# Windowed causal attention followed by a mixture-of-experts layer, both normalised

A Trainium2 kernel in raw Bass, and a series of changes to it. Each change is traced through the code, then its result is given.

The tensor, scalar, vector, Pool and sync engines each run their own program, attention is laid out over numbered slots, eight slots per batch, and semaphore counts are what order one engine against another. Queries and keys are projected into `misc` banks, split into three bf16 parts and stacked; a first pass of `scores` gives the vector engine row maxima in `take_maxima`, and a second pass, `turned_scores`, gives the scalar engine the scores with the maxima subtracted. `exponentials` fills `probs[g]`, the Pool engine zeroes the positions outside the causal window in `mask_probs`, and `weigh_values` multiplies by the values into `o_bank`. The output is projected, added to the input rows and normalised, then routed through gated experts whose shares are added into `x1` and normalised again. PSUM banks are reused between these stages, so many waits guard a bank and not only a value.

## The inputs

The reference program's inputs, by name, type and shape:

~~~text
L0_attn_x: float32 [8, 256, 128]
L0_attn_w_qkv: float32 [384, 128]
L0_attn_w_out: float32 [128, 128]
L0_ffn_router_w: float32 [128, 8]
L0_ffn_w_in: float32 [8, 128, 128]
L0_ffn_b_in: float32 [8, 128]
L0_ffn_w_out: float32 [8, 128, 128]
L0_ffn_b_out: float32 [8, 128]
~~~

## The kernel

This version passes the check below. Parts that the changes do not touch are left out, as marked.

~~~python
import concourse.bass as bass
from concourse import mybir
from contextlib import ExitStack
F32 = mybir.dt.float32
F32R = mybir.dt.float32r
BF16 = mybir.dt.bfloat16
ALU = mybir.AluOpType
ACT = mybir.ActivationFunctionType
X_AXIS = mybir.AxisListType.X
P = 128
B = 8
T = 256
E = 128
H = 16
D = E // H
NX = 8
PARTS = 3
PRODUCTS = ((0, 1), (0, 0), (0, 2), (1, 0), (1, 1), (2, 0))
ROWS = len(PRODUCTS) * D
KROWS = ROWS + PARTS
GB = 32
PAIRS = H // 2
QUADS = H // 4
TILES = B * T // P
CH = 512
CT = CH // P
NCH = B * T // CH
VW = 32
SCALE = 1.0 / float(D) ** 0.5
EPS = 1e-5
LOAD_WARM_UP = 8
MASKED = -(2.0 ** 100)
TWO_BF16_ONES = 1.0019378662109375
STACKS = 4
PICKED = 4
TURN_MAX, VALUES, S2, PV = 8, 12, 11, 15
COPY_O, TURN_O, TURN_ATTN, PROJECT_OUT, TURN_X1, LOGITS = 22, 23, 25, 26, 30, 31
PROJECT_QK, STACK = -14, -8
LAST_S1, LAST_S2 = 8 * B - 1, 8 * B - 1 + S2
SCORE_JOBS = {0: (False, 0), 1: (True, 0), 2: (True, 2), 4: (False, 4), 5: (True, 4), 6: (True, 6)}
JOBS = 2 * len(SCORE_JOBS)
FIRST_TWICE = LAST_S1 + 2 - S2 + (LAST_S1 - S2) % 2
def batch_at(slot, offset):
    b, r = divmod(slot - offset, 8)
    return b if r == 0 and 0 <= b < B else None
def pair_at(slot):
    n = slot - S2
    return divmod(n, PAIRS) if 0 <= n < B * PAIRS else None
def quad_at(slot):
    n, r = divmod(slot - PV, 2)
    return divmod(n, QUADS) if r == 0 and 0 <= n < B * QUADS else None
def jobs_at(slot):
    b, r = divmod(slot, 8)
    if b >= B or r not in SCORE_JOBS:
        return None
    second, pair = SCORE_JOBS[r]
    return b, second, pair, b * JOBS + 2 * list(SCORE_JOBS).index(r)
def attention_moe(nc, x_t, x, wqkv_t, wout_t, router_w, w_in, b_in_t, w_out, b_out, out):
    scratch = nc.dram_tensor("scratch", [2, 2, ROWS, 2, PAIRS * T], BF16, kind="Internal").ap()
    with ExitStack() as ctx:
        def sb(name, shape, dt=F32):
            return ctx.enter_context(nc.sbuf_tensor(name, shape, dt))
        def sem(name):
            return ctx.enter_context(nc.semaphore(name))
        score_banks = ctx.enter_context(nc.psum_tensor("score_banks", [P, 3, 512], F32))
        score_bank = [score_banks[:, i, :] for i in range(3)]
        st = ctx.enter_context(nc.psum_tensor("st", [P, 2, 512], F32))
        o_bank = ctx.enter_context(nc.psum_tensor("o_bank", [P, 512], F32))
        misc = [ctx.enter_context(nc.psum_tensor(f"misc{i}", [P, 512], F32)) for i in range(2)]
        hid_bank = [score_bank[2], score_bank[0]]
        y_bank = [score_bank[1], st[:, 0, :], st[:, 1, :], o_bank[:, :]]
        gate_bank, bias_bank = misc
        ident = sb("ident", [P, P])
        ident_bf = sb("ident_bf", [P, P], BF16)
        minus_bf = sb("minus_bf", [P, P], BF16)
        edges = sb("edges", [P, 3, 64], BF16)
        idle_rows = sb("idle_rows", [P, CH], BF16)
        half_power = sb("half_power", [P, CT])
        wqkv_sb = sb("wqkv_sb", [P, 3 * E])
        wout_sb = sb("wout_sb", [P, E])
        router_sb = sb("router_sb", [P, NX])
        b_in_sb = sb("b_in_sb", [P, NX])
        b_out_rows = sb("b_out_rows", [PARTS * GB, E])
        b_out_rest = sb("b_out_rest", [PARTS * GB, E])
        b_out_part = sb("b_out_part", [PARTS * GB, E], BF16)
        b_out_stack = sb("b_out_stack", [PARTS * GB, E], BF16)
        w_in_sb = sb("w_in_sb", [P, NX, P])
        w_in_hi = sb("w_in_hi", [P, NX, P], F32R)
        w_in_lo = sb("w_in_lo", [P, NX, P], F32R)
        w_out_sb = sb("w_out_sb", [P, NX, E])
        x_t_sb = sb("x_t_sb", [P, B * T])
        x_sb = sb("x_rows", [P, TILES, E])
        parts = [sb(f"parts{i}", [P, PARTS, 2, T], BF16) for i in range(2)]
        stacks = [sb(f"stack{i}", [P, 2, PAIRS, T], BF16) for i in range(STACKS)]
        qs = [stacks[i][:, 0, :, :] for i in range(STACKS)]
# ... lines 96 to 102 left out
        max_t = [sb(f"max_t{i}", [P, T], BF16) for i in range(2)]
        probs = [sb(f"probs{g}", [P, 3, 4, P]) for g in range(QUADS)]
        o_t = sb("o_t", [P, 2, T])
        inv_sum = sb("inv_sum", [P, 2, H])
# ... lines 107 to 119 left out
        row_stat = [sb(f"row_stat{i}", [P, TILES]) for i in range(6)]
        rank_w = sb("rank_w", [P, TILES, NX])
        gate = sb("gate", [P, TILES, NX])
        gate_rest = sb("gate_rest", [P, CT, NX])
        gate_parts = sb("gate_parts", [P, CT, PARTS, GB], BF16)
        gate_t = sb("gate_t", [PARTS * GB, CH], BF16)
        hid = [sb(f"hid{i}", [P, CH]) for i in range(2)]
        stats2 = sb("stats2", [P, CT, 6])
        moments2 = sb("moments2", [P, CT, 2])
        var2 = sb("var2", [P, CT])
        rstd2 = sb("rstd2", [P, CT])
        shift2 = sb("shift2", [P, CT])
        y_sb = sb("y_sb", [P, CT, E])
        qkv_w_loaded, out_w_loaded, moe_w_loaded = sem("qkv_w_loaded"), sem("out_w_loaded"), sem("moe_w_loaded")
        router_loaded = sem("router_loaded")
        first_stacked = sem("first_stacked")
        pick_zeroed, picks_ready, max_picks = sem("pick_zeroed"), sem("picks_ready"), sem("max_picks")
        picked, even_stacked, odd_stacked = sem("picked"), sem("even_stacked"), sem("odd_stacked")
        ones_late, max_room_zeroed = sem("ones_late"), sem("max_room_zeroed")
        x_t_loaded = [sem(f"x_t_loaded{i}") for i in range(5)]
        x_loaded = [sem(f"x_loaded{i}") for i in range(B // 2)]
        base_ready, consts_ready, half_ready = sem("base_ready"), sem("consts_ready"), sem("half_ready")
        idle_zeroed, ones_ready = sem("idle_zeroed"), sem("ones_ready")
        v_zeroed, v_ones = sem("v_zeroed"), sem("v_ones")
        qk_projected, v_projected = sem("qk_projected"), sem("v_projected")
        part_top, part_rest, part_mid, part_low = sem("part_top"), sem("part_rest"), sem("part_mid"), sem("part_low")
        scratch_written = [sem(f"scratch_written{i}") for i in range(2)]
        stacked = [sem(f"stacked{i}") for i in range(STACKS)]
        max_stacked = [sem(f"max_stacked{i}") for i in range(STACKS)]
        v_padded = sem("v_padded")
        scores_ready, maxima = sem("scores_ready"), sem("maxima")
        max_rested, max_split = sem("max_rested"), sem("max_split")
        max_turned, max_copied = sem("max_turned"), sem("max_copied")
        st_ready, exp_done, masked, pv_done = sem("st_ready"), sem("exp_done"), sem("masked"), sem("pv_done")
        o_copied, o_turned, sums_inverted, normed = sem("o_copied"), sem("o_turned"), sem("sums_inverted"), sem("normed")
        attn_turned, attn_copied, projected = sem("attn_turned"), sem("attn_copied"), sem("projected")
        resid_done, stats_done, moments_done = sem("resid_done"), sem("stats_done"), sem("moments_done")
# ... lines 157 to 170 left out
        def pair_banks(n):
            return score_banks[:, 0:2, :] if n >= FIRST_TWICE and n % 2 == 0 else st
        block = ctx.enter_context(nc.Block())
        EARLY, LATE = slice(0, TILES // 2), slice(TILES // 2, TILES)
        def upper_half(ap):
            return ap.bitcast(BF16)[:, :, :, :, 1::2]
        picked_columns = ident_bf[:, :].rearrange("p (d r n) -> p n r d", d=D, r=2)[:, 0:PICKED, :, :]
        def pick_places(operand, part, a):
            return pick[:, operand, part, :, :].rearrange("p n (r c) -> p n r c", r=2)[:, :, :, a * D:(a + 1) * D]
        def picking_bank(n):
            return (st[:, 0, :], st[:, 1, :], o_bank[:, :])[n % 3]
        def max_stacks_in(b):
            return b // STACKS + (b % STACKS > 0)
        def stacks_in(b):
            return b // STACKS + (b % STACKS > 0)
        def projection_bank(b):
            return misc[1] if b == 1 else misc[0]
        @block.sync
        def _(sp):
# ... lines 190 to 219 left out
            def load_columns(i):
                cols = slice(2 * i * T, (2 * i + 2) * T)
                sp.dma_start(x_t_sb[:, cols], x_t[:, cols]).then_inc(x_t_loaded[1 + i], 16)
            def load_rows(i):
                tiles = slice(4 * i, 4 * i + 4)
                sp.dma_start(x_sb[:, tiles, :], x.rearrange("(n p) e -> p n e", p=P)[:, tiles, :]).then_inc(x_loaded[i], 16)
# ... lines 226 to 233 left out
            def stack_max(b):
                sp.wait_ge(max_copied, b + 1)
                for r in range(2):
                    sp.dma_start(qs[b % STACKS][64 * r + ROWS:64 * r + KROWS, :, :],
                                 max_t[b % 2][64 * r:64 * r + PARTS * PAIRS, :]).then_inc(max_stacked[b % STACKS], 16)
# ... lines 239 to 277 left out
            for c in range(NCH):
                for half in range(2):
                    sp.wait_ge(y_normed, c * CT + 2 * half + 2)
                    at = c * CH + half * (CH // 2)
                    sp.dma_start(out[at:at + CH // 2, :].rearrange("(n p) e -> p n e", p=P),
                                 y_sb[:, 2 * half:2 * half + 2, :]).then_inc(stored[half], 16)
            for half in range(2):
                sp.wait_ge(stored[half], NCH * 16)
        @block.gpsimd
        def _(pool):
# ... lines 288 to 290 left out
            pool.memset(edges[:, 0:2, :], 0.0).then_inc(base_ready, 1)
            pool.memset(edges[:, 2, :], MASKED).then_inc(base_ready, 1)
            pool.memset(half_power[:, :], -0.5).then_inc(half_ready, 1)
            pool.wait_ge(base_ready, 5)
            for m, one in ((minus_bf, -1.0), (ident_bf, 1.0)):
                pool.affine_select(out=m[:, :], in_=m[:, :], compare_op=ALU.not_equal, fill=one, base=0,
                                   pattern=[[-1, P]], channel_multiplier=1).then_inc(consts_ready, 1)
            for lo in (0, 64):
                pool.wait_ge(consts_ready, 2 + lo // 32)
                before, after = edges[lo:lo + 64, 0, :], edges[lo:lo + 64, 1, :]
                pool.affine_select(out=before, in_=before, compare_op=ALU.is_gt, fill=MASKED, base=0,
                                   pattern=[[1, 64]], channel_multiplier=-1).then_inc(consts_ready, 1)
                pool.affine_select(out=after, in_=after, compare_op=ALU.is_ge, fill=MASKED, base=0,
                                   pattern=[[-1, 64]], channel_multiplier=1).then_inc(consts_ready, 1)
            pool.wait_ge(consts_ready, 6)
            pool.affine_select(out=ident[:, :], in_=ident[:, :], compare_op=ALU.not_equal, fill=1.0, base=0,
                               pattern=[[-1, P]], channel_multiplier=1).then_inc(consts_ready, 1)
            for par in range(2):
                pool.memset(v_sb[par][:, :, :, :], 0.0).then_inc(v_zeroed, 1)
# ... lines 310 to 318 left out
            def stack_b_out():
                pool.wait_ge(b_out_loaded, 16 * PARTS)
                pool.tensor_copy(b_out_part[:, :], b_out_rows[:, :]).then_inc(b_out_steps, 1)
                pool.wait_ge(b_out_steps, 1)
                pool.tensor_tensor(b_out_rest[:, :], b_out_rows[:, :], b_out_part[:, :], ALU.subtract).then_inc(b_out_steps, 1)
                pool.tensor_copy(b_out_stack[0:GB, :], b_out_rows[0:GB, :]).then_inc(b_out_steps, 1)
                pool.wait_ge(b_out_steps, 3)
                pool.tensor_copy(b_out_part[:, :], b_out_rest[:, :]).then_inc(b_out_steps, 1)
                pool.wait_ge(b_out_steps, 4)
                pool.tensor_copy(b_out_stack[GB:2 * GB, :], b_out_rest[GB:2 * GB, :]).then_inc(b_out_steps, 1)
                pool.wait_ge(b_out_steps, 5)
                pool.tensor_tensor(b_out_stack[2 * GB:3 * GB, :], b_out_rest[2 * GB:3 * GB, :], b_out_part[2 * GB:3 * GB, :],
                                   ALU.subtract).then_inc(b_out_steps, 1)
                pool.wait_ge(b_out_steps, 6)
            def split_gates(c):
                def block(a):
                    return gate_parts[:, :, :, a * NX:(a + 1) * NX]
                def thrice(ap):
                    return ap.unsqueeze(2).to_broadcast([P, CT, PARTS, NX])
                own = gate[:, c * CT:(c + 1) * CT, :]
                pool.wait_ge(gate_done, 1 + c // 2)
                if c:
                    pool.wait_ge(gate_turned, c)
                pool.tensor_copy(block(0), thrice(own)).then_inc(gate_split, 1)
                pool.wait_ge(gate_split, c * 4 + 1)
                pool.tensor_tensor(gate_rest[:, :, :], own, gate_parts[:, :, 0, 0:NX], ALU.subtract).then_inc(gate_split, 1)
                pool.wait_ge(gate_split, c * 4 + 2)
                pool.tensor_copy(block(1), thrice(gate_rest[:, :, :])).then_inc(gate_split, 1)
                pool.wait_ge(gate_split, c * 4 + 3)
                pool.tensor_tensor(block(2), thrice(gate_rest[:, :, :]), block(1), ALU.subtract).then_inc(gate_split, 1)
            def first_deviation(b):
                pool.wait_ge(moments_done, 2 * b + 2)
                if b:
                    pool.wait_ge(x1_done, 2 * b)
                pool.tensor_scalar(var_eps[:, :], moments[:, :, 1], EPS, None, ALU.add).then_inc(eps_added, 1)
                pool.wait_ge(eps_added, b + 1)
                pool.tensor_tensor(rstd[:, :], var_eps[:, :], half_power[:, 0:2], ALU.pow).then_inc(rstd_done, 1)
            def mask_probs(b, g):
                pool.wait_ge(exp_done, PAIRS * b + 2 * g + 2)
                own, other = probs[g][:, 0:3:2, :, :], probs[g][:, 1, :, :]
                pool.affine_select(out=own, in_=own, compare_op=ALU.is_ge, fill=0.0, base=0,
                                   pattern=[[0, 2], [0, 4], [1, P]], channel_multiplier=-1).then_inc(masked, 1)
                pool.affine_select(out=other, in_=other, compare_op=ALU.is_gt, fill=0.0, base=0,
                                   pattern=[[0, 4], [-1, P]], channel_multiplier=1).then_inc(masked, 1)
            stack_b_out()
            for i in range(2, STACKS):
                pool.memset(ks[i], 1.0).then_inc(ones_late, 1)
            pool.wait_ge(half_ready, 1)
            for slot in range(LAST_S2 + 2):
                n = quad_at(slot + PV - S2 - 2)
                if n is not None:
                    mask_probs(*n)
                b = batch_at(slot, PROJECT_OUT + 1)
                if b is not None:
                    first_deviation(b)
            pool.wait_ge(gate_pad, 1)
            split_gates(0)
            first_deviation(B - 1)
            def second_deviation(c):
                for half in range(2):
                    two = slice(2 * half, 2 * half + 2)
                    pool.wait_ge(moments2_done, c * CT + 2 * half + 2)
                    pool.tensor_scalar(var2[:, two], moments2[:, two, 1], EPS, None, ALU.add).then_inc(eps2_added, 1)
                    pool.wait_ge(eps2_added, c * 2 + half + 1)
                    pool.tensor_tensor(rstd2[:, two], var2[:, two], half_power[:, two], ALU.pow).then_inc(rstd2_done, 1)
            for c in range(NCH):
                if c + 1 < NCH:
                    split_gates(c + 1)
                second_deviation(c)
        @block.scalar
        def _(act):
            def exponentials(b, p):
                g = p // 2
                if p % 2 == 0 and b:
                    act.wait_ge(pv_done, QUADS * (b - 1) + g + 1)
                act.wait_ge(st_ready, PAIRS * b + p + 1)
                two = slice(2 * (p % 2), 2 * (p % 2) + 2)
                nc.scalar.activation(probs[g][:, :, two, :].rearrange("p k j c -> p j k c"),
                                     pair_banks(PAIRS * b + p)[:, :, 0:3 * P].rearrange("p j (k c) -> p j k c", k=3), ACT.Exp, scale=SCALE).then_inc(exp_done, 1)
            def take_top(b):
                act.wait_ge(qk_projected, b + 1)
                if b >= 2:
                    act.wait_ge(scratch_written[b % 2], 80 * (b // 2))
                nc.scalar.activation(parts[b % 2][:, 0, :, :], projection_bank(b)[:, :].rearrange("p (a t) -> p a t", a=2), ACT.Copy).then_inc(part_top, 1)
            def take_middle(b):
                act.wait_ge(part_rest, b + 1)
                nc.scalar.activation(parts[b % 2][:, 1, :, :], projection_bank(b)[:, :].rearrange("p (a t) -> p a t", a=2), ACT.Copy).then_inc(part_mid, 1)
# ... lines 406 to 412 left out
            def pad_v(b):
                act.wait_ge(v_projected, b + 1)
                if b >= 2:
                    act.wait_ge(pv_done, QUADS * (b - 1))
                else:
                    act.wait_ge(v_ones, 8)
# ... lines 419 to 423 left out
            def copy_output(b):
                act.wait_ge(pv_done, QUADS * (b + 1))
                if b:
                    act.wait_ge(o_turned, b)
                nc.scalar.activation(o_t[:, :, :], o_bank[:, :].rearrange("p (t q) -> p t q", t=2), ACT.Copy).then_inc(o_copied, 1)
            def copy_attention(b):
                act.wait_ge(attn_turned, b + 1)
                if b:
                    act.wait_ge(projected, b)
                nc.scalar.activation(attn_t[:, :], misc[0][:, 0:T], ACT.Copy).then_inc(attn_copied, 1)
# ... lines 434 to 439 left out
            def copy_logits(b):
                act.wait_ge(logits_ready, b + 1)
                nc.scalar.activation(logits[:, 2 * b:2 * b + 2, :],
                                     misc[0][:, 0:2 * NX].rearrange("p (n e) -> p n e", n=2), ACT.Copy).then_inc(logits_copied, 1)
            def route_exponentials(tiles, k):
                act.wait_ge(route_shifted, k)
                nc.scalar.activation(route[1][:, tiles, :], route[0][:, tiles, :], ACT.Exp).then_inc(route_exp, 1)
            def fill_picks():
                act.wait_ge(pick_zeroed, 1)
                act.wait_ge(consts_ready, 2)
                for a, (part, _) in enumerate(PRODUCTS):
                    nc.scalar.activation(pick_places(0, part, a), picked_columns, ACT.Copy).then_inc(picks_ready, 1)
            def take_even(n):
                act.wait_ge(picked, n + 1)
                nc.scalar.activation(stacks[0][0:ROWS, :, n, :], picking_bank(n)[0:ROWS, :].rearrange("p (o t) -> p o t", o=2), ACT.Copy).then_inc(even_stacked, 1)
# ... lines 455 to 479 left out
            def copy_gates(c):
                act.wait_ge(gate_turned, c + 1)
                if c:
                    act.wait_ge(bias_ready, c)
                nc.scalar.activation(gate_t[:, :], gate_bank[0:PARTS * GB, :].bitcast(BF16)[:, 0:CH], ACT.Copy).then_inc(gate_copied, 1)
# ... lines 485 to 523 left out
        def _(dve):
# ... lines 525 to 532 left out
            def route_shift(tiles, last):
                wide = row_stat[0][:, tiles].unsqueeze(2).to_broadcast([P, TILES // 2, NX])
                dve.wait_ge(logits_copied, last + 1)
                link(nc.vector.tensor_reduce(row_stat[0][:, tiles], logits[:, tiles, :], X_AXIS, ALU.max))
                nc.vector.tensor_tensor(route[0][:, tiles, :], logits[:, tiles, :], wide, ALU.subtract).then_inc(route_shifted, 1)
            def choose(tiles, k, stage, meanwhile=None):
                def wide(ap):
                    return ap[:, tiles].unsqueeze(2).to_broadcast([P, TILES // 2, NX])
# ... lines 541 to 563 left out
            def take_low(b):
                p = parts[b % 2]
                dve.wait_ge(part_mid, b + 1)
                nc.vector.tensor_tensor(p[:, 2, :, :], projection_bank(b)[:, :].rearrange("p (a t) -> p a t", a=2), p[:, 1, :, :],
                                        ALU.subtract).then_inc(part_low, 1)
            def take_maxima(b, second, pair, job):
# ... lines 570 to 572 left out
                for r in range(2):
                    dve.wait_ge(scores_ready, job + r + 1)
                    bank = score_bank[(job + r) % 3]
                    if second:
                        nc.vector.tensor_reduce(top[:, 1, r, pair:pair + 2], bank[:, 0:384].rearrange("p (h c) -> p h c", h=2),
                                                X_AXIS, ALU.max, negate=True).then_inc(maxima, 1)
                    else:
                        nc.vector.tensor_reduce(top[:, 0, r, pair:pair + 4], bank[:, :].rearrange("p (h c) -> p h c", h=4),
                                                X_AXIS, ALU.max, negate=True).then_inc(maxima, 1)
            def split_max(b):
                part = max_parts[b % 2]
# ... lines 584 to 603 left out
            def first_residual(b):
                dve.wait_ge(projected, b + 1)
                dve.wait_ge(x_loaded[b // 2], 16)
                if b:
                    dve.wait_ge(x1_done, 2 * b)
                nc.vector.tensor_tensor(resid[:, :, :], misc[1][:, 0:T].rearrange("p (n e) -> p n e", n=2),
                                        x_sb[:, 2 * b:2 * b + 2, :], ALU.add).then_inc(resid_done, 1)
            def first_stats(b):
                dve.wait_ge(resid_done, b + 1)
                for n in range(2):
                    nc.vector.bn_stats(stats[:, n, :], resid[:, n, :]).then_inc(stats_done, 1)
            def first_moments(b):
                dve.wait_ge(stats_done, 2 * b + 2)
                for n in range(2):
                    nc.vector.bn_aggr(moments[:, n, :], stats[:, n, :]).then_inc(moments_done, 1)
            def first_norm(b):
                dve.wait_ge(rstd_done, b + 1)
                for n in range(2):
                    nc.vector.tensor_scalar(x1[:, 2 * b + n, :], resid[:, n, :], moments[:, n, 0:1], rstd[:, n:n + 1],
                                            ALU.subtract, ALU.mult).then_inc(x1_done, 1)
            def split_x1(b):
                cols = slice(b * T, (b + 1) * T)
                dve.wait_ge(x1_copied, b + 1)
                nc.vector.tensor_copy(x1_hi[:, cols], x1_t[:, :]).then_inc(x1_hi_done, 1)
                dve.wait_ge(x1_hi_done, b + 1)
                nc.vector.tensor_tensor(x1_lo[:, cols], x1_t[:, :], x1_hi[:, cols].bitcast(F32), ALU.subtract).then_inc(x1_lo_done, 1)
            def split_weights():
                dve.wait_ge(moe_w_loaded, 16 * 3)
                nc.vector.tensor_copy(w_in_hi[:, :, :], w_in_sb[:, :, :]).then_inc(w_hi_done, 1)
                dve.wait_ge(w_hi_done, 1)
                nc.vector.tensor_tensor(w_in_lo[:, :, :], w_in_sb[:, :, :], w_in_hi[:, :, :].bitcast(F32), ALU.subtract).then_inc(w_lo_done, 1)
            def ones_below(i):
                nc.vector.memset(ks[i].rearrange("p n t -> p (n t)").bitcast(F32), TWO_BF16_ONES).then_inc(ones_ready, 1)
# ... lines 637 to 647 left out
            def take_odd(n):
                dve.wait_ge(picked, n + 1)
                nc.vector.tensor_copy(stacks[0][64:64 + ROWS, :, n, :], picking_bank(n)[64:64 + ROWS, :].rearrange("p (o t) -> p o t", o=2)).then_inc(odd_stacked, 1)
# ... lines 651 to 662 left out
            for slot in range(LAST_S2 + 1):
                b = batch_at(slot, TURN_O + 1)
                if b is not None:
                    normalise(b)
                b = batch_at(slot, PROJECT_OUT + 1)
                if b is not None:
                    first_stats(b)
                    first_moments(b)
                b = batch_at(slot, TURN_X1 - 1)
                if b is not None:
                    first_norm(b)
                n = jobs_at(slot)
                if n is not None:
                    take_maxima(*n)
                b = batch_at(slot, TURN_MAX - 1)
                if b is not None:
                    split_max(b)
                b = batch_at(slot, PROJECT_OUT)
                if b is not None:
                    first_residual(b)
                b = batch_at(slot, PROJECT_QK + 1)
                if b is not None:
                    take_low(b)
                b = batch_at(slot, TURN_X1 + 1)
                if b is not None:
                    split_x1(b)
                if slot == LAST_S1 + 2:
                    split_weights()
                if slot == LAST_S1 + 1:
                    route_shift(EARLY, B // 2 - 1)
                if slot > LAST_S1 + 3 and slot <= LAST_S1 + 7:
                    choose(EARLY, 1, slot - LAST_S1 - 4)
            def token_rows(c, n):
                return x1[:, c * CT + n, :]
            def add_share(c, e, n):
                nc.vector.scalar_tensor_tensor(token_rows(c, n), y_bank[e % 4][:, n * E:(n + 1) * E], gate[:, c * CT + n, e:e + 1],
                                               token_rows(c, n), ALU.mult, ALU.add).then_inc(y_added, 1)
            def add_tile(c, e, n):
                if n == 0:
# ... lines 702 to 708 left out
            def add_expert(c, e):
                for n in range(CT):
                    add_tile(c, e, n)
# ... lines 712 to 722 left out
            def add_bias(c):
                dve.wait_ge(bias_ready, c + 1)
                dve.wait_ge(y_added, c * (NX * CT) + (NX - 2) * CT)
                rows = x1[:, c * CT:(c + 1) * CT, :]
                nc.vector.tensor_tensor(rows, bias_bank[:, :].rearrange("p (n e) -> p n e", n=CT), rows, ALU.add).then_inc(bias_added, 1)
            def second_stats(c, half):
                dve.wait_ge(y_added, c * (NX * CT) + (NX - 1) * CT + 2 * half + 2)
                for n in (2 * half, 2 * half + 1):
                    nc.vector.bn_stats(stats2[:, n, :], token_rows(c, n)).then_inc(stats2_done, 1)
            def second_moments(c, half):
                dve.wait_ge(stats2_done, c * CT + 2 * half + 2)
                for n in (2 * half, 2 * half + 1):
                    nc.vector.bn_aggr(moments2[:, n, :], stats2[:, n, :]).then_inc(moments2_done, 1)
            def second_norm(c, half):
                dve.wait_ge(rstd2_done, c * 2 + half + 1)
                dve.wait_ge(stored[half], c * 16)
                for n in (2 * half, 2 * half + 1):
                    nc.vector.tensor_scalar(y_sb[:, n, :], token_rows(c, n), moments2[:, n, 0:1], rstd2[:, n:n + 1],
                                            ALU.subtract, ALU.mult).then_inc(y_normed, 1)
            def second_shift(c):
                dve.wait_ge(rstd2_done, c * 2 + 2)
                nc.vector.scalar_tensor_tensor(shift2[:, :], moments2[:, :, 0], -1.0, rstd2[:, :], ALU.mult, ALU.mult).then_inc(shift2_ready, 1)
# ... lines 745 to 790 left out
        def _(pe):
            mm = nc.tensor.matmul
            def keep_warm(count, bank=o_bank[:, :]):
                for _ in range(count):
                    mm(bank, idle_rows[:, 0:P], idle_rows[:, :], start=True, stop=True)
# ... lines 796 to 801 left out
            def subtract_top(b):
                pe.wait_ge(part_top, b + 1)
                mm(projection_bank(b)[:, :], minus_bf[:, :], parts[b % 2][:, 0, :, :], start=False, stop=True, skip_group_check=True).then_inc(part_rest, 1)
            def project_v(b):
                if b == 1:
# ... lines 807 to 812 left out
                last.then_inc(v_projected, 1)
            def scores(b, second, pair, job):
                q, k = qs[b % STACKS], ks[b % STACKS]
                heads, width = (2, 192) if second else (4, P)
                if job == 0:
                    pe.wait_ge(even_stacked, PICKED)
                    pe.wait_ge(odd_stacked, PICKED)
                if job == JOBS // 2:
                    pe.wait_ge(first_stacked, 64)
                if b and job % JOBS == 0:
                    pe.wait_ge(stacked[b % STACKS], 64 * stacks_in(b))
                for r in range(2):
                    if job + r >= 3:
                        pe.wait_ge(maxima, job + r - 2)
                    bank = score_bank[(job + r) % 3][:, 0:heads * width].rearrange("p (h c) -> p h c", h=heads)
                    rows = slice(64 * r, 64 * r + 64)
                    for half in range(2):
                        cols = slice(64 * half, 64 * half + 64)
                        if second:
                            at = bank[cols, :, :].rearrange("p h (a c) -> p h a c", a=3)[:, :, 0:3:2, :]
                            mask = edges[rows, 0:2, :].unsqueeze(1).to_broadcast([64, heads, 2, 64])
                        elif half:
                            at = bank[cols, :, 64:P]
                            mask = edges[rows, 1, :].unsqueeze(1).to_broadcast([64, heads, 64])
                        else:
                            at = bank[cols, :, :]
                            mask = edges[rows, 1:3, :].rearrange("p a c -> p (a c)").unsqueeze(1).to_broadcast([64, heads, P])
                        mm(at, ident_bf[rows, 64 * r:64 * r + 64], mask, start=True, stop=True)
                for i in range(heads):
                    for r in range(2):
                        rows = slice(64 * r, 64 * r + ROWS)
                        bank = score_bank[(job + r) % 3]
                        for half in range(2):
                            lo = 64 * half
                            if second:
                                keys, queries = slice(lo, lo + 192), slice(P + lo, P + lo + 64)
                            else:
                                keys, queries = slice(0, 64 + lo), slice(lo, lo + 64)
                            last = mm(bank[lo:lo + 64, i * width:i * width + keys.stop - keys.start], q[rows, pair + i, queries], k[rows, pair + i, keys],
                                      start=False, stop=True, skip_group_check=True)
                        if i == heads - 1:
                            last.then_inc(scores_ready, 1)
            def turned_scores(b, p):
                q, k = qs[b % STACKS], ks[b % STACKS]
                if b == 0 and p == 0:
                    pe.wait_ge(max_copied, 1)
                    pe.wait_ge(max_picks, 3)
                elif p == 0:
                    pe.wait_ge(max_stacked[b % STACKS], 32 * max_stacks_in(b))
                n = PAIRS * b + p
                if n == FIRST_TWICE:
                    pe.wait_ge(maxima, B * JOBS)
                elif n > FIRST_TWICE:
                    pe.wait_ge(exp_done, n - 1)
                elif n:
                    pe.wait_ge(exp_done, n)
                to = pair_banks(n)
                for kt in range(2):
                    for half in range(2):
                        for r in range(2):
                            rows, cols = slice(64 * r, 64 * r + (KROWS if b else ROWS)), slice(64 * half, 64 * half + 64)
                            at = kt * P + 64 * half
                            last = mm(to[cols, r, kt * T:kt * P + T], k[rows, p, at:at + 64], q[rows, p, kt * P:T], start=b > 0 or kt == 0, stop=b > 0, skip_group_check=True)
                for kt in range(2):
                    for half in range(2):
                        for r in range(2):
                            if b == 0:
                                rows, cols = slice(64 * r, 64 * r + 64), slice(64 * half, 64 * half + 64)
                                last = mm(to[cols, r, kt * T:kt * P + T], pick_max[rows, p, :], max_t[0][rows, kt * P:T], start=False, stop=True, skip_group_check=True)
                last.then_inc(st_ready, 1)
            def weigh_values(b, g):
                t, s = g // 2, g % 2
                pe.wait_ge(masked, 2 * (QUADS * b + g) + 2)
                if g == 0:
                    pe.wait_ge(v_padded, 4 * b + 4)
                    if b:
                        pe.wait_ge(o_copied, b)
                for kt in range(2):
                    for j in range(4):
                        v = v_sb[b % 2][:, kt, 4 * g + j, :]
                        rows = slice(VW * j, VW * (j + 1))
                        if kt == 0:
                            last = mm(o_bank[rows, t * T:(t + 1) * T], v, probs[g][:, 0:2, j, :], start=s == 0, stop=s == 1, skip_group_check=True)
                        else:
                            last = mm(o_bank[rows, t * T + P:(t + 1) * T], v, probs[g][:, 2, j, :], start=False, stop=s == 1, skip_group_check=True)
                last.then_inc(pv_done, 1)
            def pick_pair(n):
                if n >= 3:
                    pe.wait_ge(even_stacked, n - 2)
                    pe.wait_ge(odd_stacked, n - 2)
                for operand in range(2):
                    for part in range(PARTS):
                        last = mm(picking_bank(n)[:, operand * T:(operand + 1) * T], pick[:, operand, part, n, :], parts[0][:, part, operand, :],
                                  start=operand + part == 0, stop=part == PARTS - 1, skip_group_check=True)
                last.then_inc(picked, 1)
            def turn_max(b):
                turned = misc[0][:, :].bitcast(BF16)
                if b >= 3:
                    pe.wait_ge(logits_copied, b - 2)
                elif b:
                    pe.wait_ge(part_low, b + 2)
                pe.wait_ge(max_split, b + 1)
                for n in range(2):
                    upper = max_room[b % 2][:, n, :, :].rearrange("p r c -> p (r c)").bitcast(BF16)[:, 1::2]
                    last = nc.tensor.transpose(turned[:, n * P:(n + 1) * P], upper, ident_bf[:, :])
                last.then_inc(max_turned, 1)
            def turn_output(b):
# ... lines 920 to 954 left out
            def first_layer(c, e):
                n = c * NX + e
                if n == 1:
                    pe.wait_ge(exp_done, B * PAIRS - 1)
                if n >= 2:
                    pe.wait_ge(gelu_done, n - 1)
# ... lines 961 to 964 left out
            def second_layer(c, e):
# ... lines 966 to 969 left out
                if n == 1:
                    pe.wait_ge(exp_done, B * PAIRS)
                if n == 3:
                    pe.wait_ge(o_copied, B)
# ... lines 974 to 976 left out
            def turn_gates(c):
                pe.wait_ge(gate_split, c * 4 + 4)
                turned = gate_bank[0:PARTS * GB, :].bitcast(BF16)
                for n in range(CT):
                    last = nc.tensor.transpose(turned[:, n * P:(n + 1) * P], gate_parts[:, n, :, :].rearrange("p a g -> p (a g)"), ident_bf[:, :])
                last.then_inc(gate_turned, 1)
            def biases(c):
                pe.wait_ge(gate_copied, c + 1)
                if c:
                    pe.wait_ge(bias_added, c)
                else:
                    pe.wait_ge(b_out_steps, 6)
                for n in range(CT):
                    last = mm(bias_bank[:, n * E:(n + 1) * E], gate_t[:, n * P:(n + 1) * P], b_out_stack[:, :], start=True, stop=True)
                last.then_inc(bias_ready, 1)
            def unit(c, e):
                first_layer(c, e)
                second_layer(c, e - 1)
            pe.wait_ge(idle_zeroed, 1)
            keep_warm(LOAD_WARM_UP)
            pe.wait_ge(qkv_w_loaded, 16)
            pe.wait_ge(consts_ready, 1)
            for b in range(2):
                pe.wait_ge(x_t_loaded[b], 16)
                project_qk(b)
                subtract_top(b)
            pe.wait_ge(picks_ready, 2 * len(PRODUCTS))
            pe.wait_ge(part_low, 1)
            for n in range(PICKED):
                pick_pair(n)
            pe.wait_ge(consts_ready, 7)
            for slot in range(LAST_S2 + 1):
                n = pair_at(slot)
                if n is not None:
                    turned_scores(*n)
                elif 0 < slot < S2:
                    keep_warm(2)
                n = jobs_at(slot)
                if n is not None:
                    scores(*n)
                b = batch_at(slot, TURN_MAX)
                if b is not None:
                    turn_max(b)
                b = batch_at(slot, TURN_ATTN)
                if b is not None:
                    if b == 0:
                        pe.wait_ge(out_w_loaded, 16)
                    turn_attention(b)
                b = batch_at(slot, PROJECT_OUT)
                if b is not None:
                    project_out(b)
                b = batch_at(slot, PROJECT_QK)
                if b is not None:
                    if b % 2 == 0:
                        pe.wait_ge(x_t_loaded[1 + b // 2], 16)
                    if b == 2:
                        pe.wait_ge(part_low, 2)
                    elif b < 5:
                        pe.wait_ge(max_copied, b - 2)
                    else:
                        pe.wait_ge(attn_copied, b - 4)
                    project_qk(b)
                b = batch_at(slot, VALUES)
                if b is not None:
                    project_v(b)
                b = batch_at(slot, TURN_X1)
                if b is not None:
                    turn_x1(b)
                b = batch_at(slot, TURN_O)
                if b is not None:
                    turn_output(b)
                b = batch_at(slot, LOGITS)
                if b is not None:
                    if b == 0:
                        pe.wait_ge(router_loaded, 16)
                    route_logits(b)
                n = quad_at(slot)
                if n is not None:
                    weigh_values(*n)
                b = batch_at(slot, PROJECT_QK + 1)
                if b is not None:
                    subtract_top(b)
                if slot > LAST_S1 + 1 and slot < LAST_S2 - 1:
                    keep_warm(2, hid_bank[0])
                if slot == LAST_S2 - 1:
                    pe.wait_ge(w_lo_done, 1)
                    first_layer(0, 0)
            weigh_values(B - 1, QUADS - 2)
            first_layer(0, 1)
            second_layer(0, 0)
            weigh_values(B - 1, QUADS - 1)
            unit(0, 2)
            turn_x1(B - 2)
            unit(0, 3)
            route_logits(B - 2)
            turn_output(B - 1)
            unit(0, 4)
            turn_attention(B - 1)
            unit(0, 5)
            project_out(B - 1)
            unit(0, 6)
# ... lines 1078 to 1105 left out
_OUT = (B, T, E)
def kernel(L0_attn_x, L0_attn_w_qkv, L0_attn_w_out, L0_ffn_router_w, L0_ffn_w_in, L0_ffn_b_in, L0_ffn_w_out, L0_ffn_b_out):
# ... lines 1108 to 1130 left out
    args = [nc.dram_tensor(name, a.shape, F32, kind="ExternalInput").ap() for name, a in arrays.items()]
    args.append(nc.dram_tensor("out", (B * T, E), F32, kind="ExternalOutput").ap())
# ... lines 1133 to 1136 left out
~~~

## The check

Each version is built for the chip and then run in the instruction-level simulator with its race detector on. The run must end, and the outputs must be finite and agree with the reference within bounds. A version can fail by a data race (a PSUM bank conflict among them), a semaphore race, a deadlock, NaN or inf, wrong values, a read of memory that it has not written, or a refusal by the build. The simulator fills memory that was never written with NaN and refuses most reads of bytes that still belong to an earlier tile.

## Change 1, to the kernel above

~~~diff
--- before.py
+++ after.py
@@ -74,6 +74,7 @@
         ident_bf = sb("ident_bf", [P, P], BF16)
         minus_bf = sb("minus_bf", [P, P], BF16)
         edges = sb("edges", [P, 3, 64], BF16)
+        late_masks = sb("late_masks", [P, 2, 2, P], BF16)
         idle_rows = sb("idle_rows", [P, CH], BF16)
         half_power = sb("half_power", [P, CT])
         wqkv_sb = sb("wqkv_sb", [P, 3 * E])
@@ -135,6 +136,7 @@
         first_stacked = sem("first_stacked")
         pick_zeroed, picks_ready, max_picks = sem("pick_zeroed"), sem("picks_ready"), sem("max_picks")
         picked, even_stacked, odd_stacked = sem("picked"), sem("even_stacked"), sem("odd_stacked")
+        late_base, late_masks_ready = sem("late_base"), sem("late_masks_ready")
         ones_late, max_room_zeroed = sem("ones_late"), sem("max_room_zeroed")
         x_t_loaded = [sem(f"x_t_loaded{i}") for i in range(5)]
         x_loaded = [sem(f"x_loaded{i}") for i in range(B // 2)]
@@ -363,10 +365,21 @@
             stack_b_out()
             for i in range(2, STACKS):
                 pool.memset(ks[i], 1.0).then_inc(ones_late, 1)
+            pool.memset(late_masks[:, :, :, :], 0.0).then_inc(late_base, 1)
+            pool.wait_ge(late_base, 1)
+            for half in range(2):
+                for lo in (0, 64):
+                    pool.wait_ge(late_masks_ready, 4 * half + lo // 32)
+                    own, other = late_masks[lo:lo + 64, half, 0, :], late_masks[lo:lo + 64, half, 1, :]
+                    pool.affine_select(out=own, in_=own, compare_op=ALU.is_ge, fill=MASKED, base=-64 * half,
+                                       pattern=[[1, P]], channel_multiplier=-1).then_inc(late_masks_ready, 1)
+                    pool.affine_select(out=other, in_=other, compare_op=ALU.is_gt, fill=MASKED, base=64 * half,
+                                       pattern=[[-1, P]], channel_multiplier=1).then_inc(late_masks_ready, 1)
+            pool.wait_ge(late_masks_ready, 8)
             pool.wait_ge(half_ready, 1)
             for slot in range(LAST_S2 + 2):
                 n = quad_at(slot + PV - S2 - 2)
-                if n is not None:
+                if n is not None and 2 * (QUADS * n[0] + n[1]) < FIRST_TWICE:
                     mask_probs(*n)
                 b = batch_at(slot, PROJECT_OUT + 1)
                 if b is not None:
@@ -680,7 +693,7 @@
                 b = batch_at(slot, PROJECT_OUT)
                 if b is not None:
                     first_residual(b)
-                b = batch_at(slot, PROJECT_QK + 1)
+                b = batch_at(slot, PROJECT_QK + 2)
                 if b is not None:
                     take_low(b)
                 b = batch_at(slot, TURN_X1 + 1)
@@ -867,22 +880,33 @@
                 elif n:
                     pe.wait_ge(exp_done, n)
                 to = pair_banks(n)
+                whole = 0 < b and n < FIRST_TWICE
+                if n == FIRST_TWICE:
+                    pe.wait_ge(late_masks_ready, 8)
                 for kt in range(2):
                     for half in range(2):
                         for r in range(2):
                             rows, cols = slice(64 * r, 64 * r + (KROWS if b else ROWS)), slice(64 * half, 64 * half + 64)
                             at = kt * P + 64 * half
-                            last = mm(to[cols, r, kt * T:kt * P + T], k[rows, p, at:at + 64], q[rows, p, kt * P:T], start=b > 0 or kt == 0, stop=b > 0, skip_group_check=True)
+                            last = mm(to[cols, r, kt * T:kt * P + T], k[rows, p, at:at + 64], q[rows, p, kt * P:T],
+                                      start=whole or kt == 0, stop=whole, skip_group_check=True)
                 for kt in range(2):
                     for half in range(2):
                         for r in range(2):
+                            if n >= FIRST_TWICE:
+                                rows, cols = slice(64 * r, 64 * r + 64), slice(64 * half, 64 * half + 64)
+                                late = late_masks[rows, half, 0:2 - kt, :].rearrange("p k c -> p (k c)")
+                                last = mm(to[cols, r, kt * T:kt * P + T], ident_bf[rows, 64 * r:64 * r + 64], late, start=False, stop=True, skip_group_check=True)
                             if b == 0:
                                 rows, cols = slice(64 * r, 64 * r + 64), slice(64 * half, 64 * half + 64)
                                 last = mm(to[cols, r, kt * T:kt * P + T], pick_max[rows, p, :], max_t[0][rows, kt * P:T], start=False, stop=True, skip_group_check=True)
                 last.then_inc(st_ready, 1)
             def weigh_values(b, g):
                 t, s = g // 2, g % 2
-                pe.wait_ge(masked, 2 * (QUADS * b + g) + 2)
+                if 2 * (QUADS * b + g) < FIRST_TWICE:
+                    pe.wait_ge(masked, 2 * (QUADS * b + g) + 2)
+                else:
+                    pe.wait_ge(exp_done, 2 * (QUADS * b + g) + 2)
                 if g == 0:
                     pe.wait_ge(v_padded, 4 * b + 4)
                     if b:
~~~

The change builds `late_masks` and adds them in `turned_scores` for pairs from `FIRST_TWICE` on, drops `mask_probs` for those pairs, and runs `take_low` one slot later. Two things are to be checked: whether each mask matmul in `turned_scores` finds the written-bits of its score columns set and adds to them, and whether `take_low` reads its `projection_bank` before the tensor engine next writes that bank.

`FIRST_TWICE` is 54, so pairs 54 to 63 have `whole` false. Their four `kt == 0` matmuls carry `start=True`, one per bank `r` and 64-partition `half`; each clears its bank's bits on its own two quadrants and sets columns 0:256. The `kt == 1` matmuls find columns 256:384 clear, overwrite and set them. The mask matmuls come after all eight, with `start=False`, on the same ranges. By the Trainium skill's PSUM page they add where the bit is set, so every column holds score plus mask. Pair 54 has waited for all eight `late_masks_ready` increments, and the quads without `mask_probs`, 27 to 31, are awaited through `exp_done`.

`take_low(b)`, b from 2 to 7, runs in vector slot 8b-12. Among the printed uses, `misc[0]` is next written by `route_logits(b-5)` in tensor slot 8b-9 or, for b below 5, by `turn_max(b-2)` in slot 8b-8. Before both, `scores` of slot 8b-10 waits for `maxima` at 12(b-2)+9, raised by `take_maxima` of vector slot 8b-11. That instruction stands behind `take_low(b)` in a strict FIFO queue, so the bank has been read.

Verdict: it passes the check.

Result: the version passed the check.

## Change 2, on top of change 1

~~~diff
--- before.py
+++ after.py
@@ -379,7 +379,7 @@
             pool.wait_ge(half_ready, 1)
             for slot in range(LAST_S2 + 2):
                 n = quad_at(slot + PV - S2 - 2)
-                if n is not None and 2 * (QUADS * n[0] + n[1]) < FIRST_TWICE:
+                if n is not None:
                     mask_probs(*n)
                 b = batch_at(slot, PROJECT_OUT + 1)
                 if b is not None:
@@ -693,7 +693,7 @@
                 b = batch_at(slot, PROJECT_OUT)
                 if b is not None:
                     first_residual(b)
-                b = batch_at(slot, PROJECT_QK + 2)
+                b = batch_at(slot, PROJECT_QK + 1)
                 if b is not None:
                     take_low(b)
                 b = batch_at(slot, TURN_X1 + 1)
~~~

The change runs `mask_probs` for every quad again, beside the masks from `late_masks`, and returns `take_low` to slot `PROJECT_QK + 1`. Two things are to be checked: whether `weigh_values` reads `probs[g]` of the late quads only after every write of `mask_probs` to it, and whether `exponentials` refills `probs[g]` only after `mask_probs` has finished with the previous batch's values.

`mask_probs` waits `exp_done` for `PAIRS * b + 2 * g + 2`, then rewrites `probs[g]` in place and raises `masked` twice. `weigh_values` waits for `masked` only while `2 * (QUADS * b + g) < FIRST_TWICE`, which is below 54, so quads 0 to 26. Quad 27 is batch 6, `g` 3: its branch is `pe.wait_ge(exp_done, 2 * (QUADS * b + g) + 2)`, a count of 56. `mask_probs(6, 3)` waits for the same 56. One increment therefore releases both: the Pool engine may write `probs[3]` while the tensor engine reads it, and the `masked` increments of this quad are not awaited by that read. This is a data race on `probs[3]`.

`exponentials(7, 6)` refills `probs[3]` after `pv_done` reaches 28, which `weigh_values(6, 3)` raises. Since that call did not wait for `masked`, the count says nothing about `mask_probs(6, 3)` either. The read is met first, because 28 is reached only through it.

The late masks are already meant to zero these exponentials where the Pool pass writes zero; the check refuses the unordered access all the same.

Verdict: it fails with a data race.

Result: the version failed with a data race.

~~~text
RaceCondition: Single-core race (core 0)
READ(probs3) without proper synchronization with prior op WRITE(probs3) which is Pool instruction #120, but this READ is only synchronized with Pool instructions through #119.
Prior Instruction I-434 :  PL TensorScalarAffineSelect wait:S[exp_done]>=56 out=[dt.float32@probs3_set:[[1536, 128], [1024, 2], [1, 512]]] in=[R[Pool_zero], dt.float32@probs3_set:[[1536, 128], [1024, 2], [1, 512]]] base=0 pattern=[[0, 2], [0, 4], [1, 128]] channel_multiplier=-1 compare_op=AluOpType.is_ge fill_value=nan  update:S[masked]++1
[cut]
~~~

## Change 3, on top of change 1

~~~diff
--- before.py
+++ after.py
@@ -693,7 +693,7 @@
                 b = batch_at(slot, PROJECT_OUT)
                 if b is not None:
                     first_residual(b)
-                b = batch_at(slot, PROJECT_QK + 2)
+                b = batch_at(slot, PROJECT_QK + 1)
                 if b is not None:
                     take_low(b)
                 b = batch_at(slot, TURN_X1 + 1)
@@ -888,8 +888,7 @@
                         for r in range(2):
                             rows, cols = slice(64 * r, 64 * r + (KROWS if b else ROWS)), slice(64 * half, 64 * half + 64)
                             at = kt * P + 64 * half
-                            last = mm(to[cols, r, kt * T:kt * P + T], k[rows, p, at:at + 64], q[rows, p, kt * P:T],
-                                      start=whole or kt == 0, stop=whole, skip_group_check=True)
+                            last = mm(to[cols, r, kt * T:kt * P + T], k[rows, p, at:at + 64], q[rows, p, kt * P:T], start=b > 0 or kt == 0, stop=b > 0, skip_group_check=True)
                 for kt in range(2):
                     for half in range(2):
                         for r in range(2):
~~~

The change gives the score matmuls of `turned_scores` the flags `start=b > 0 or kt == 0` and `stop=b > 0` for all pairs, and returns `take_low` to slot `PROJECT_QK + 1`. Two things are to be checked: whether the written-bits of the `kt == 0` columns are still set when `late_masks` is added, and whether `take_low` gets `part_mid` without a circular wait.

For pairs 54 to 63, batch 6 or 7, the flag `start=b > 0 or kt == 0` is true for both values of `kt`. The four `kt == 0` matmuls write columns 0:256 and set their bits. Then the `kt == 1` matmuls write 256:384 of the same banks and partitions, again with `start=True`. On the Trainium skill's PSUM page such a matmul clears the bits of the whole 2 KiB bank on the quadrants it writes, leaving the data. Columns 0:256 are now clear.

The mask matmuls follow with `start=False`. On 256:384 they add; on 0:256 they overwrite. Those scores become 0 or `MASKED`, so `exponentials` gives weight 1 to every permitted key of the first key block. Batch 7 loses its scores there in all eight pairs, and its outputs are wrong with no error raised.

`take_low(b)`, in vector slot 8b-13, needs `subtract_top(b)` of tensor slot 8b-13. That slot has no `scores` job; the last one, in slot 8b-14, needs `maxima` from vector slot 8b-15. Nothing there waits on work behind `take_low`, so this place makes no circle.

Verdict: it gives wrong values.

Result: the version gave wrong values.

~~~text
output 0 (8, 256, 128): relative error 6.630e-02 (under 2e-2 is asked for); farthest at (7, 17, 117): 1.3692591190338135 for 0.3745262622833252
~~~
